# Splitting the low-half subtraction of the shared-expert hidden activations between the Pool and Vector engines

A Trainium2 kernel in raw Bass, reviewed for correctness before it was run.

## The reference

~~~python
import numpy as np
import jax
import jax.numpy as jnp
def _softmax(x, axis=-1):
    return jax.nn.softmax(x, axis=axis)
def _gelu(x):
    return jax.nn.gelu(x, approximate=True)
def _silu(x):
    return jax.nn.silu(x)
def _sigmoid(x):
    return jax.nn.sigmoid(x)
def _layernorm(x, axis=-1, eps=1e-05):
    m = jnp.mean(x, axis=axis, keepdims=True)
    v = jnp.var(x, axis=axis, keepdims=True)
    return (x - m) / jnp.sqrt(v + eps)
def _scatter_add(tgt, idx, src, axis=0):
    return tgt.at[idx].add(src)
def _segment_sum(src, seg, n):
    return jax.ops.segment_sum(src, seg, n)
kernel_name = 'mk_sandwich_d1_jaxref_r4_043234'
def setup_inputs(seed: int=0):
    np.random.seed(seed)
    _w = jnp.asarray
    def _L0_attn_setup():
        import jax, jax.numpy as jnp
        import numpy as np
        D_MODEL = 256
        N_HEADS = 32
        HEAD_DIM = D_MODEL // N_HEADS
        EPS = 1e-05
        key = jax.random.key(seed)
        ks = jax.random.split(key, 6)
        B, S = (2, 512)
        scale = 1.0 / np.sqrt(D_MODEL)
        return {'x': jax.random.normal(ks[0], (B, S, D_MODEL), dtype=jnp.float32), 'Wqkv_w': jax.random.normal(ks[1], (3 * D_MODEL, D_MODEL), dtype=jnp.float32) * scale, 'Wqkv_b': jax.random.normal(ks[2], (3 * D_MODEL,), dtype=jnp.float32) * 0.01, 'gn_w': jnp.ones((D_MODEL,), dtype=jnp.float32), 'gn_b': jnp.zeros((D_MODEL,), dtype=jnp.float32), 'out_w': jax.random.normal(ks[3], (D_MODEL, D_MODEL), dtype=jnp.float32) * scale, 'out_b': jax.random.normal(ks[4], (D_MODEL,), dtype=jnp.float32) * 0.01}
    _L0_attn_in = _L0_attn_setup()
    def _L0_ffn_setup():
        import jax, jax.numpy as jnp
        import numpy as np
        TOP_K = 2
        def _ffn(x, gw, uw, dw):
            return jax.nn.silu(x @ gw.T) * (x @ uw.T) @ dw.T
        key = jax.random.key(seed)
        ks = jax.random.split(key, 8)
        w = lambda k, shape: jax.random.normal(k, shape, jnp.float32) * 0.02
        return dict(x=jax.random.normal(ks[0], (4, 512, 256), jnp.float32), gate_w=w(ks[1], (8, 256)), expert_gate=w(ks[2], (8, 704, 256)), expert_up=w(ks[3], (8, 704, 256)), expert_down=w(ks[4], (8, 256, 704)), shared_gate=w(ks[5], (704, 256)), shared_up=w(ks[6], (704, 256)), shared_down=w(ks[7], (256, 704)))
    _L0_ffn_in = _L0_ffn_setup()
    _d = {'L0_attn_x': _L0_attn_in['x'], 'L0_attn_Wqkv_w': _L0_attn_in['Wqkv_w'], 'L0_attn_Wqkv_b': _L0_attn_in['Wqkv_b'], 'L0_attn_gn_w': _L0_attn_in['gn_w'], 'L0_attn_gn_b': _L0_attn_in['gn_b'], 'L0_attn_out_w': _L0_attn_in['out_w'], 'L0_attn_out_b': _L0_attn_in['out_b'], 'L0_ffn_gate_w': _L0_ffn_in['gate_w'], 'L0_ffn_expert_gate': _L0_ffn_in['expert_gate'], 'L0_ffn_expert_up': _L0_ffn_in['expert_up'], 'L0_ffn_expert_down': _L0_ffn_in['expert_down'], 'L0_ffn_shared_gate': _L0_ffn_in['shared_gate'], 'L0_ffn_shared_up': _L0_ffn_in['shared_up'], 'L0_ffn_shared_down': _L0_ffn_in['shared_down']}
    _x0 = _d['L0_attn_x']
    _d['L0_attn_x'] = jax.random.normal(jax.random.fold_in(jax.random.key(seed), 1), (8, 512, 256), dtype=_x0.dtype)
    del _x0
    return _d
def reference(L0_attn_x, L0_attn_Wqkv_w, L0_attn_Wqkv_b, L0_attn_gn_w, L0_attn_gn_b, L0_attn_out_w, L0_attn_out_b, L0_ffn_gate_w, L0_ffn_expert_gate, L0_ffn_expert_up, L0_ffn_expert_down, L0_ffn_shared_gate, L0_ffn_shared_up, L0_ffn_shared_down):
    def _L0_attn_ref(x, Wqkv_w, Wqkv_b, gn_w, gn_b, out_w, out_b):
        import jax, jax.numpy as jnp
        import numpy as np
        D_MODEL = 256
        N_HEADS = 32
        HEAD_DIM = D_MODEL // N_HEADS
        EPS = 1e-05
        B, S, Dm = x.shape
        H, Dh = (N_HEADS, HEAD_DIM)
        qkv = x @ Wqkv_w.T + Wqkv_b
        qkv = qkv.reshape(B, S, 3, H, Dh)
        q, k, v = (qkv[:, :, 0], qkv[:, :, 1], qkv[:, :, 2])
        a = jnp.einsum('bthd,bshd->bhts', q, k)
        ctx = jnp.einsum('bhts,bshd->bthd', a, v)
        g = ctx.transpose(0, 2, 3, 1)
        mean = g.mean(axis=(2, 3), keepdims=True)
        var = ((g - mean) ** 2).mean(axis=(2, 3), keepdims=True)
        gh = (g - mean) * jax.lax.rsqrt(var + EPS)
        gh = gh * gn_w.reshape(H, Dh, 1) + gn_b.reshape(H, Dh, 1)
        ctx = gh.transpose(0, 3, 1, 2).reshape(B, S, Dm)
        return ctx @ out_w.T + out_b
    def _L0_ffn_ref(x, gate_w, expert_gate, expert_up, expert_down, shared_gate, shared_up, shared_down):
        import jax, jax.numpy as jnp
        import numpy as np
        TOP_K = 2
        def _ffn(x, gw, uw, dw):
            return jax.nn.silu(x @ gw.T) * (x @ uw.T) @ dw.T
        B, S, H = x.shape
        xf = x.reshape(-1, H)
        T = xf.shape[0]
        E = expert_gate.shape[0]
        shared = _ffn(xf, shared_gate, shared_up, shared_down)
        logits = xf @ gate_w.T
        probs = jax.nn.softmax(logits, axis=-1)
        topw, topi = jax.lax.top_k(probs, TOP_K)
        topw = topw / (topw.sum(-1, keepdims=True) + 1e-20)
        comb = jnp.zeros((T, E), xf.dtype).at[jnp.arange(T)[:, None], topi].add(topw)
        def body(acc, ws):
            gw, uw, dw, wcol = ws
            return (acc + _ffn(xf, gw, uw, dw) * wcol[:, None], None)
        routed, _ = jax.lax.scan(body, jnp.zeros_like(xf), (expert_gate, expert_up, expert_down, comb.T))
        return (shared + routed).reshape(B, S, H)
    x = L0_attn_x
    x = x + _layernorm(_L0_attn_ref(_layernorm(x, axis=-1), L0_attn_Wqkv_w, L0_attn_Wqkv_b, L0_attn_gn_w, L0_attn_gn_b, L0_attn_out_w, L0_attn_out_b), axis=-1)
    x = x + _layernorm(_L0_ffn_ref(_layernorm(x, axis=-1), L0_ffn_gate_w, L0_ffn_expert_gate, L0_ffn_expert_up, L0_ffn_expert_down, L0_ffn_shared_gate, L0_ffn_shared_up, L0_ffn_shared_down), axis=-1)
    return x
_drawn_inputs = setup_inputs
def setup_inputs(seed=0):
    import zlib
    import numpy as np
    out = dict(_drawn_inputs(seed))
    spreads = {'L0_attn_gn_w': (1.0, 0.2), 'L0_attn_gn_b': (0.0, 0.1)}
    factors = {}
    for name, (base, spread) in spreads.items():
        noise = np.random.default_rng([zlib.crc32(name.encode()), seed]).standard_normal(out[name].shape)
        drawn = base * np.exp(spread * noise) if base else spread * noise
        out[name] = jnp.asarray(drawn.astype(out[name].dtype))
    for name, factor in factors.items():
        out[name] = (out[name] * factor).astype(out[name].dtype)
    return out
~~~

## The kernel before

This version failed with a data race:

~~~text
RaceCondition: Serialization hazard (Pool instruction with Q7 core 4 reading SBUF partitions 64-79 then Pool instruction with Q7 core 0 reading SBUF partitions 64-79): the earlier instruction is Pool instruction #33 and engine Pool is only synchronized with Pool instructions through #32 when the current instruction issues; two Q7 cores both reading, or both writing, the same 16 SBUF partitions at the same time can corrupt data and hang the Pool engine (seen on trn2 hardware). Make the Pool engine wait for the earlier instruction's completion before it issues the current one.
Earlier instruction:
I-289 :  PL TensorTensor wait:S[hi_made]>=5 out=[dt.float16@hT_set+2304:[[2816, 128], [1, 256]]] in=[dt.float32@hf_set:[[512, 128], [1, 256]], dt.float16@hT_set+2048:[[2816, 128], [1, 256]]] op=AluOpType.subtract  update:S[lo_made]++1
Current instruction:
I-291 :  PL TensorTensor wait:S[hi_made]>=6 out=[dt.float16@hT_set+182784:[[2816, 64], [1, 256]]] in=[dt.float32@hf_set+33024:[[512, 64], [1, 256]], dt.float16@hT_set+182784:[[2816, 64], [1, 256]]] op=AluOpType.subtract  update:S[lo_made]++1
~~~

Parts that the change does not touch are left out, as marked.

~~~python
from contextlib import ExitStack
import concourse.bass as bass
from concourse import mybir
F32 = mybir.dt.float32
F16 = mybir.dt.float16
I32 = mybir.dt.int32
BF16 = mybir.dt.bfloat16
ALU = mybir.AluOpType
ACT = mybir.ActivationFunctionType
AX = mybir.AxisListType
P = 128
B, S, D = 8, 512, 256
HD = 8
TOK = B * S
NT = S // P
KD = D // P
E = 8
F = 704
FC = 6
GU = 2 * F
GJ = GU // P
TW = 256
TT = TW // P
NTILE = 2 * TOK // TW + E - 1
NCOL = NTILE * TT
NTB = TOK // P
EPS = 1e-5
X_SCALE = 2.0 ** 11
SLOT_GU = 2 * KD * GU
SLOT_DN = FC * 2 * D
NSLOT = E + 1
ORDER = [("G", 0), ("ln1_stats",), ("H", 0), ("ctx",), ("G", 1), ("ctx_out",), ("channel_stats",), ("H", 1), ("G", 2), ("group_mean",), ("H", 2),
# ... lines 33 to 39 left out
FIRST_HALF = ("ln1_stats", "ln1_apply", "turn1", "turn1_out", "q", "q_out", "kv", "kv_out", "state", "state_out")
LAST_ORDER = [("G", 0), ("ctx",), ("H", 0), ("route_probs", 0), ("ctx_out",), ("G", 1), ("channel_stats",), ("H", 1), ("G", 2), ("group_mean",),
# ... lines 42 to 47 left out
TAIL = [("G", 0), ("G", 1), ("H", 0), ("H", 1), ("G", 2), ("D", 0), ("route_top1", 1), ("H", 2), ("route_top2", 1), ("D", 1), ("prep_max", 0),
# ... lines 49 to 55 left out
KV_USES = [10, 11, 12, 13]
NA = 3
USES_FIRST = [TURN1, TURN1 + 1, QU, QU + 1] + KV_USES + [STATE]
USES_SECOND = [CTX, CTX + 1, GMEAN, GVAR, OUT, OUT + 1, TURN2, TURN2 + 1, LOGIT]
TERMS = [(k, hw, hx) for k in range(KD) for hw, hx in ((0, 0), (0, 1), (1, 0))]
def uses(b):
    first = USES_FIRST if not isinstance(b, int) or b < B - 1 else []
    second = USES_SECOND if not isinstance(b, int) or b >= 0 else []
    return sorted(first + second)
def build(nc, x_in, gu_in, dn_in, wqkv_in, wout_in, cols_in, rows_in, out):
    xf = x_in.rearrange("b s d -> (b s) d")
    of = out.rearrange("b s d -> (b s) d")
    with ExitStack() as ctx:
        def sb(name, cols, dt=F32, parts=P):
            return ctx.enter_context(nc.sbuf_tensor(name, [parts, cols], dt))
        def sem(name):
            return ctx.enter_context(nc.semaphore(name))
        xn2_d = nc.dram_tensor("xn2_d", (TOK, D + E), F32, kind="Internal").ap()
        x2_d = nc.dram_tensor("x2_d", (TOK, D), F32, kind="Internal").ap()
        acc_d = nc.dram_tensor("acc_d", (TOK + P, D), F32, kind="Internal").ap()
# ... lines 76 to 91 left out
        outb = attw[:, 2560:2816]
        silu = sb("silu", 2 * TW)
        hf = sb("hf", 2 * TW)
        hT = sb("hT", (FC * 2 - 1) * TW, F16)
        ysb = sb("ysb", TT * D)
        ident = sb("ident", P)
# ... lines 98 to 134 left out
        PART = ((0, NTB - NT), (NTB - NT, NTB))
        def part_of(a, n, per=E):
            return a[:, PART[n][0] * per:PART[n][1] * per]
        OHB = 4
# ... lines 139 to 146 left out
        GB = 4
        NGRP = B // GB
# ... lines 149 to 152 left out
        ps = [ctx.enter_context(nc.psum_tensor(f"ps{i}", [P, 512], F32)) for i in range(8)]
# ... lines 154 to 205 left out
        hi_made = sem("hi_made")
        lo_made = sem("lo_made")
        dn_done = sem("dn_done")
        y_made = sem("y_made")
# ... lines 210 to 256 left out
        def staged(gu, dn, n):
            return gu[:, n * GU:(n + 1) * GU] if n < KD else dn[:, (n - KD) * FC // 2 * D:(n - KD + 1) * FC // 2 * D]
        def scale_of(slot, n, lo=0, hi=P):
            return sc[lo:hi, bass.ds(slot * 4 + n, 1)]
        def passed(eng):
            eng.sem_inc(wait_passed, 1)
        READ = {LOGIT: (logits_made, 1, 1), STATE: (state_made, 1, 1), GMEAN: (gmean_made, 1, 1), GVAR: (gvar_made, 1, 1)}
# ... lines 264 to 270 left out
        def bank_ready(pe, b, n):
            here = [m for m in uses(b) if m < n and m % NA == n % NA]
            back = [m for m in uses(b - 1) if m % NA == n % NA] if b > 0 or not here and b >= 0 else []
            if not here and not back:
                return
            rnd, m = (b, here[-1]) if here else (b - 1, back[-1])
            s, per, count = READ[m]
            pe.wait_ge(s, (rnd + 1 if m in USES_FIRST else rnd) * per + count)
        def use_done(eng, b, n):
            before = 0 if isinstance(b, int) and b < 0 else len(USES_FIRST) + b * (len(USES_FIRST) + len(USES_SECOND))
            eng.wait_ge(att_done, before + uses(b).index(n) + 1)
        def steps(b):
# ... lines 283 to 292 left out
        NG = 4
        block = ctx.enter_context(nc.Block())
        @block.sync
        def _(sp):
# ... lines 297 to 321 left out
                    if not isinstance(b, int) or b < B - 2:
                        use_done(sp, b, STATE)
                        load_x(b + 2)
                    stage_slot(b + 1)
                if not isinstance(b, int) or b > 0:
                    store_shared(2 * b - 1)
            def store_shared(t):
                sp.wait_ge(y_made, (t + 3) * TT)
                sp.dma_start(acc_d[bass.ds(t * TW, TW), :].rearrange("(t p) d -> p t d", p=P),
                             ysb[:, :].rearrange("p (t d) -> p t d", t=TT)).then_inc(y_stored, 16)
            load_stage(0, stg_gu, stg_dn)
            sp.dma_start(acc_d[TOK:TOK + P, :], xf[0:P, :]).then_inc(spare_rows, 16)
            use_done(sp, -1, STATE)
            load_x(1)
            batch(0)
            for b in range(1, B):
                batch(b)
            sp.wait_ge(x2_stored, B * 16)
            sp.wait_ge(xn2_stored, B * 16)
            sp.wait_ge(xhl_made, B * KD)
            sp.wait_ge(logits_made, B)
            sp.wait_ge(prep_lo, E * NG)
            load_stage(E, last_gu, last_dn)
            sp.wait_ge(comb_made, 2)
            sp.dma_start(xn2_d[:, D:D + E].rearrange("(t p) e -> p t e", p=P), r_t.rearrange("p (t e) -> p t e", e=E)).then_inc(comb_stored, 16)
            for u in range(2):
                store_shared(2 * B - 2 + u)
            def load_rows(arr, src, loaded, flying):
                for n in range(B):
                    if n >= flying:
                        sp.wait_ge(loaded[(n - flying) % GB], 16 * ((n - flying) // GB + 1))
                    sp.dma_start(arr[:, n], src[n * S:(n + 1) * S, :].rearrange("(t p) d -> p t d", p=P)).then_inc(loaded[n % GB], 16)
            sp.wait_ge(gu_done, FC * (2 * B + NTILE))
            load_rows(x2_rows, x2_d, x2_loaded, 2)
            sp.wait_ge(dn_done, FC * (2 * B + NTILE + 1))
            sp.wait_ge(scattered, 16 * TT * NTILE)
            load_rows(y_rows, acc_d, acc_loaded, GB)
            with sp.Fori(0, B) as n:
                sp.wait_ge(out_made, n + 1)
                sp.dma_start(of[bass.ds(n * S, S), :].rearrange("(t p) d -> p t d", p=P), rows_of(x2_rows, 0, n)).then_inc(out_stored, 16)
            sp.wait_ge(out_stored, 16 * B)
        @block.gpsimd
        def _(pool):
            g = nc.gpsimd
            g.memset(ident[:, :], 0.0).then_inc(link_p, 1)
            g.memset(ones[:, :], 1.0).then_inc(link_p, 1)
            g.memset(upper[:, :], 1.0).then_inc(link_p, 1)
            g.memset(mask[:, :], 1.0).then_inc(link_p, 1)
            g.memset(mhalf[:, :], -0.5).then_inc(link_p, 1)
            g.memset(ones16[:, :], 1.0).then_inc(link_p, 1)
            g.iota(iota_i, pattern=[[1, P]], base=0, channel_multiplier=0).then_inc(link_p, 1)
            pool.wait_ge(link_p, 7)
            g.affine_select(out=ident[:, :], in_=ident[:, :], compare_op=ALU.not_equal, fill=1.0, base=0,
                            pattern=[[-1, P]], channel_multiplier=1).then_inc(const_made, 1)
            g.affine_select(out=upper[:, :], in_=upper[:, :], compare_op=ALU.is_gt, fill=0.0, base=0,
                            pattern=[[1, P]], channel_multiplier=-1).then_inc(const_made, 1)
            m3 = mask[:, :].rearrange("p (h c) -> p h c", c=HD)
            g.affine_select(out=m3, in_=m3, compare_op=ALU.is_ge, fill=0.0, base=0,
                            pattern=[[-HD, P // HD], [0, HD]], channel_multiplier=1).then_inc(link_p, 1)
            pool.wait_ge(link_p, 8)
            g.affine_select(out=m3, in_=m3, compare_op=ALU.is_ge, fill=0.0, base=HD - 1,
                            pattern=[[HD, P // HD], [0, HD]], channel_multiplier=-1).then_inc(const_made, 1)
            g.tensor_copy(iota16[:, :], iota_i).then_inc(const_made, 1)
            g.iota(lohi_i[:, 0:NTB], pattern=[[P, NTB]], base=0, channel_multiplier=1).then_inc(link_p, 1)
            g.iota(posi[:, 0:E], pattern=[[-1, E]], base=E, channel_multiplier=0).then_inc(link_p, 1)
            pool.wait_ge(link_p, 10)
            g.tensor_copy(tokf[:, :], lohi_i[:, 0:NTB]).then_inc(const_made, 1)
            g.tensor_copy(rev[:, :], posi[:, 0:E]).then_inc(const_made, 1)
            def hidden_lo(t, c):
                q = t * FC + c
                pool.wait_ge(hi_made, q + 1)
                h = hf[:, c % 2 * TW:(c % 2 + 1) * TW]
                hi = hT[:, c * 2 * TW:c * 2 * TW + TW]
                if c < FC - 1:
                    lo = hT[:, c * 2 * TW + TW:(c + 1) * 2 * TW]
                    g.tensor_tensor(lo, h, hi, ALU.subtract).then_inc(lo_made, 1)
                else:
                    g.tensor_tensor(hi[64:P], h[64:P], hi[64:P], ALU.subtract).then_inc(lo_made, 1)
            def ffn_step(n, t0):
                if n > 0:
                    hidden_lo(t0 + (n - 1) // FC, (n - 1) % FC)
                if n == 2 * FC - 1:
                    hidden_lo(t0 + n // FC, n % FC)
            def root(n, b, cols):
                pool.wait_ge(ve_made[n], b + 1)
                g.tensor_tensor(rstd[n][:, 0:cols], ve[n][:, 0:cols], mhalf[:, 0:cols], ALU.pow).then_inc(rstd_made[n], 1)
            def batch(b):
                for step in steps(b):
                    if step[0] == "ln1_stats":
                        root(LN1, b + 1, NT)
                    if step[0] == "H":
                        ffn_step(step[1], 2 * b - 2)
                    if step[0] == "ctx_norm":
                        root(GN, b, KD)
                    if step[0] == "lno_stats":
                        root(LNO, b, NT)
                    if step[0] == "x2":
                        root(LN2, b, NT)
            batch(-1)
            batch(0)
            for b in range(1, B):
                batch(b)
            for step in TAIL:
                if step[0] == "one_hots":
                    pool.wait_ge(remainders_made, 1)
                    for h in range(1, OHB):
                        j = OHB * step[1] + h
                        wait(pool, onehot_used, j - OHB + 1)
                        for m in range(2):
                            n = m * NTB + j
                            ins = g.tensor_scalar(oh_lo[:, h, m, :], iota16[:, :], lof[:, n:n + 1], None, ALU.is_equal)
                        ins.then_inc(onehot_lo_made, 1)
            pool.wait_ge(idx_made, 2)
            pool.wait_ge(xn2_stored, B * 16)
            pool.wait_ge(comb_stored, 16)
            def gather_x(i, r, first):
                if not first:
                    pool.wait_ge(xg_turned, i - 1)
                    pool.wait_ge(yw_made, i - 1)
                    pool.wait_ge(xg_loaded[r], 16 * (i - r))
                g.tensor_copy(idxc[:, 2 * r:2 * r + 2], idx[:, bass.ds(i * TT, TT)]).then_inc(idxc_made, 1)
                pool.wait_ge(idxc_made, i + 1)
                passed(pool)
                for t in range(TT):
                    g.indirect_dma_start(xg[:, r, t, :], None, xn2_d[:, :],
                                         bass.IndirectOffsetOnAxis(ap=idxc[:, 2 * r + t:2 * r + t + 1], axis=0)).then_inc(xg_loaded[r], 16)
            def scatter(i, r, ahead=True):
                pool.wait_ge(y_made, (2 * B + i + 3) * TT)
                g.tensor_copy(idxc[:, 4:6], idx_s[:, bass.ds(i * TT, TT)]).then_inc(idxs_made, 1)
                pool.wait_ge(idxs_made, i + 1)
                passed(pool)
                for t in range(TT):
                    g.indirect_dma_start(acc_d, bass.IndirectOffsetOnAxis(ap=idxc[:, 4 + t:5 + t], axis=0), ysb[:, t * D:(t + 1) * D], None,
                                         compute_op=ALU.add).then_inc(scattered, 16)
                    if t == 0 and ahead:
                        gather_x(i + 3, r, False)
                    pool.wait_ge(scattered, 16 * (TT * i + t + 1))
                    passed(pool)
                pool.sem_inc(y_added, 1)
            gather_x(0, 0, True)
            gather_x(1, 1, True)
            pool.wait_ge(y_stored, 16 * (2 * B + 1))
            pool.wait_ge(spare_rows, 16)
            gather_x(2, 0, False)
            with pool.Fori(0, (NTILE - 3) // 2) as pair:
                scatter(2 * pair, 1)
                scatter(2 * pair + 1, 0)
            for i in range(NTILE - 3, NTILE):
                scatter(i, 0, False)
            with pool.Fori(0, NGRP) as k:
                for r in range(GB):
                    pool.wait_ge(x2_loaded[r], 16 * (k + 1))
                    pool.wait_ge(cmb_norm, NT * (GB * k + r + 1))
                    passed(pool)
                    g.tensor_tensor(rows_of(x2_rows, k, r), rows_of(x2_rows, k, r), rows_of(y_rows, k, r), ALU.add).then_inc(out_made, 1)
        @block.scalar
        def _(act):
# ... lines 479 to 483 left out
            act.wait_ge(wscale_made, 1)
            for lo, hi in ((0, D), (D, 3 * D)):
                a.activation(wqkvT[:, 0, :, lo:hi], early[:, :, lo:hi], ACT.Copy, scale=colv[:, 6:7]).then_inc(w_hi_made, 1)
            act.wait_ge(setup_loaded, 48)
            def gate_up(t, c, slot):
# ... lines 489 to 491 left out
                if c < FC - 1:
                    a.activation(silu[:, c % 2 * TW:(c % 2 + 1) * TW], gu_ps[c % 2][:, 0:TW], ACT.Silu,
                                 scale=scale_of(slot, 0)).then_inc(silu_made, 1)
                else:
                    a.activation(silu[64:P, TW:2 * TW], gu_ps[1][0:64, 0:TW], ACT.Silu,
                                 scale=scale_of(slot, 0, 0, 64)).then_inc(silu_made, 1)
            def hidden_hi(t, c):
                q = t * FC + c
                act.wait_ge(h_made, q + 3)
                act.wait_ge(dn_done, q + 1)
                h = hf[:, c % 2 * TW:(c % 2 + 1) * TW]
                o = hT[:, c * 2 * TW:c * 2 * TW + TW]
                if c < FC - 1:
                    a.copy(o, h).then_inc(hi_made, 1)
                else:
                    a.copy(o[0:64], h[64:P])
                    a.copy(o[64:P], h[64:P]).then_inc(hi_made, 1)
            def y_out(t, u, slot, routed=None):
                act.wait_ge(dn_done, FC + (t + 1) * FC)
                if routed is None:
                    act.wait_ge(y_stored, 16 * (t + 1))
                else:
                    act.wait_ge(y_added, routed + 1)
                    act.wait_ge(yw_made, routed + 1)
                passed(act)
                for tt in range(TT):
                    by = scale_of(slot, 2) if routed is None else yw[:, TT * u + tt:TT * u + tt + 1]
                    ins = a.activation(ysb[:, tt * D:(tt + 1) * D], y_bank(u, tt), ACT.Copy, scale=by)
                    ins.then_inc(y_made, 1)
            def ffn_step(kind, n, t0, slot):
                t, c = t0 + n // FC, n % FC
                if kind == "H":
                    gate_up(t, c, slot)
                    if n > 0:
                        hidden_hi(t0 + (n - 1) // FC, (n - 1) % FC)
                    if n == 2 * FC - 1:
                        hidden_hi(t, c)
# ... lines 529 to 638 left out
        def _(pe):
# ... lines 640 to 642 left out
            def gate_up(t, c, slot, x, x_sem, x_count):
# ... lines 644 to 646 left out
                pe.wait_ge(h_made, q + 1)
                halves = ((c, 0), (5 + c, TW)) if c < FC - 1 else ((GJ - 1, 0),)
                for j, at in halves:
                    o = gu_ps[c % 2][:, at:at + TW]
                    for n, (k, hw, hx) in enumerate(TERMS):
                        ins = te.matmul(o, slot_gu(slot, hw, k, j), x(hx, k), start=(n == 0), stop=(n == len(TERMS) - 1))
                ins.then_inc(gu_done, 1)
            def down(t, u, c, slot, tiles_out=2):
                q = t * FC + c
                if c == 0:
                    pe.wait_ge(y_made, (t + tiles_out) * TT)
                pe.wait_ge(lo_made, q + 3)
                for tt in range(TT):
                    def h(hl):
                        at = (c * 2 + hl) * TW + tt * P
                        return hT[:, at:at + P]
                    pairs = ((0, 0), (0, 1), (1, 0)) if c < FC - 1 else ((0, 0), (0, 1))
                    for n, (hh, hw) in enumerate(pairs):
                        ins = te.matmul(y_bank(u, tt), h(hh), slot_dn(slot, c, hw), start=(c == 0 and n == 0),
                                        stop=(c == FC - 1 and n == 1))
                ins.then_inc(dn_done, 1)
            def ffn_step(kind, n, t0, b):
                t, c = t0 + n // FC, n % FC
                if kind == "G":
                    u = n // FC
                    gate_up(t, c, 0, lambda h, k: xhl_v[:, h, k, u * TW:(u + 1) * TW], xhl_made, b * KD)
                elif kind == "D":
                    down(t, 0, c, 0)
# ... lines 675 to 786 left out
            def routed(i, r, slot, before, turn=True, later=None):
# ... lines 788 to 797 left out
                if before is not None:
                    down(t - 1, 1 - r, 5, before)
                after = later() if later else None
                gu(3)
                down(t, r, 0, slot, 2 if isinstance(i, int) and i == 0 else 1)
                if turn:
                    turn_x(i + 1, 1 - r, isinstance(i, int) and i == 0)
# ... lines 805 to 832 left out
        def _(dve):
            v = nc.vector
            dve.sem_inc(h_made, 2)
            dve.sem_inc(lo_made, 2)
            def weight_scale():
                dve.wait_ge(wqkv_staged, 16)
                v.tensor_reduce(mx[:, 0:1], early, AX.XY, ALU.max, apply_absolute_value=True).then_inc(setup_link, 1)
                dve.wait_ge(const_made, 6)
                dve.wait_ge(setup_link, 1)
                v.tensor_scalar(diag[:, 0:P], ident[:, :], mx[:, 0:1], None, ALU.mult)
                v.tensor_scalar(diag[:, P:2 * P], ident[:, :], mx[:, 0:1], None, ALU.mult).then_inc(diag_made, 1)
                dve.wait_ge(max_spread, 1)
                v.tensor_reduce(mxa[:, 0:2], max_ps[:, 0:2 * P].rearrange("p (a n) -> p a n", a=2), AX.X, ALU.max).then_inc(max_read, 1)
                dve.wait_ge(max_read, 1)
                v.tensor_scalar(pw[:, 0:1], mxa[:, 0:1], 2.0 ** -30, None, ALU.max).then_inc(setup_link, 1)
                dve.wait_ge(setup_link, 2)
                v.tensor_scalar(pw[:, 2:3].bitcast(I32), pw[:, 0:1].bitcast(I32), 0x7F800000, None, ALU.bitwise_and).then_inc(setup_link, 1)
                dve.wait_ge(setup_link, 3)
                v.reciprocal(pw[:, 0:1], pw[:, 2:3]).then_inc(setup_link, 1)
                dve.wait_ge(setup_link, 4)
                v.tensor_scalar(colv[:, 6:7], pw[:, 0:1], 2.0 ** 14, None, ALU.mult)
                v.tensor_scalar(colv[:, 7:8], pw[:, 2:3], 2.0 ** -14 / X_SCALE, None, ALU.mult).then_inc(wscale_made, 1)
                dve.wait_ge(wscale_made, 1)
            def weight_lo():
                for n, (lo, hi) in enumerate(((0, D), (D, 3 * D))):
                    dve.wait_ge(w_hi_made, n + 1)
                    v.scalar_tensor_tensor(out=wqkvT[:, 1, :, lo:hi], in0=early[:, :, lo:hi], scalar=colv[:, 6:7], in1=wqkvT[:, 0, :, lo:hi],
                                           op0=ALU.mult, op1=ALU.subtract).then_inc(w_lo_made, 1)
                dve.wait_ge(setup_loaded, 48)
                dve.wait_ge(const_made, 6)
            L_FIRST, L_SECOND, L_PREP = 2, 9, 4
            links = [0]
            def linked(ins, base):
                ins.then_inc(link_v, 1)
                links[0] += 1
                dve.wait_ge(link_v, base + links[0])
            def link_base(b):
                return 0 if isinstance(b, int) and b < 0 else L_FIRST + b * (L_FIRST + L_SECOND + L_PREP)
            def stats(src, b, n, base):
                for t in range(NT):
                    ins = v.bn_stats(st6[n][:, 6 * t:6 * t + 6], src[:, t, :])
                linked(ins, base)
                for t in range(NT):
                    ins = v.bn_aggr(mv[n][:, 2 * t:2 * t + 2], st6[n][:, 6 * t:6 * t + 6])
                linked(ins, base)
                v.tensor_scalar(ve[n][:, :], mv[n].rearrange("p (t s) -> p t s", s=2)[:, :, 1], EPS, None, ALU.add).then_inc(ve_made[n], 1)
            def normalise(rows, n):
                for t in range(NT):
                    ins = v.tensor_scalar(rows[:, t, :], rows[:, t, :], mv[n][:, 2 * t:2 * t + 1], rstd[n][:, t:t + 1], ALU.subtract, ALU.mult)
                return ins
            def gate_up(t, c, slot):
                q = t * FC + c
                dve.wait_ge(silu_made, q + 1)
                dve.wait_ge(lo_made, q + 1)
                lo = 0 if c < FC - 1 else 64
                up = gu_ps[c % 2][:, TW:2 * TW] if c < FC - 1 else gu_ps[1][64:P, 0:TW]
                v.scalar_tensor_tensor(out=hf[lo:P, c % 2 * TW:(c % 2 + 1) * TW], in0=up, scalar=scale_of(slot, 1, lo, P),
                                       in1=silu[lo:P, c % 2 * TW:(c % 2 + 1) * TW], op0=ALU.mult, op1=ALU.mult).then_inc(h_made, 1)
            def hidden_lo(t, c):
                q = t * FC + c
                dve.wait_ge(hi_made, q + 1)
                h = hf[:, c % 2 * TW:(c % 2 + 1) * TW]
                hi = hT[:, c * 2 * TW:c * 2 * TW + TW]
                if c < FC - 1:
                    lo = hT[:, c * 2 * TW + TW:(c + 1) * 2 * TW]
                    v.tensor_tensor(lo, h, hi, ALU.subtract).then_inc(lo_made, 1)
                else:
                    v.tensor_tensor(hi[64:P], h[64:P], hi[64:P], ALU.subtract).then_inc(lo_made, 1)
            def ffn_step(kind, n, t0, slot):
                if kind == "H":
                    gate_up(t0 + n // FC, n % FC, slot)
                    if t0 < 2 * B - 2:
                        return
                    if n > 0:
                        hidden_lo(t0 + (n - 1) // FC, (n - 1) % FC)
                    if n == 2 * FC - 1:
                        hidden_lo(t0 + n // FC, n % FC)
            def prep_max(s, n, gu, dn):
                dve.wait_ge(stage_loaded, 32 * (s + 1))
                part = staged(gu, dn, n) if n < KD else dn
                v.tensor_reduce(mx[:, n:n + 1], part, AX.X, ALU.max, apply_absolute_value=True).then_inc(mx_made, 1)
            def prep_diag(s):
                dve.wait_ge(mx_made, 3 * s + 3)
                dve.wait_ge(max_spread, s + 1)
                v.tensor_scalar(diag[:, 0:P], ident[:, :], mx[:, 0:1], None, ALU.mult).then_inc(diag_half, 1)
                v.tensor_scalar(diag[:, P:2 * P], ident[:, :], mx[:, 2:3], None, ALU.mult)
                dve.wait_ge(diag_half, s + 1)
                v.scalar_tensor_tensor(out=diag[:, 0:P], in0=ident[:, :], scalar=mx[:, 1:2], in1=diag[:, 0:P], op0=ALU.mult, op1=ALU.max).then_inc(diag_made, 1)
            def prep_scale(s, base):
                dve.wait_ge(max_spread, s + 2)
                wait(dve, prep_lo, s * NG)
                def l2(ins):
                    linked(ins, base)
                v.tensor_reduce(mxa[:, 0:2], max_ps[:, 0:2 * P].rearrange("p (a n) -> p a n", a=2), AX.X, ALU.max).then_inc(max_read, 1)
                dve.wait_ge(max_read, s + 2)
                l2(v.tensor_scalar(pw[:, 0:2], mxa[:, 0:2], 2.0 ** -30, None, ALU.max))
                l2(v.tensor_scalar(pw[:, 2:4].bitcast(I32), pw[:, 0:2].bitcast(I32), 0x7F800000, None, ALU.bitwise_and))
                l2(v.reciprocal(pw[:, 0:2], pw[:, 2:4]))
                v.tensor_scalar(pw[:, 4:6], pw[:, 0:2], 2.0 ** 14, None, ALU.mult)
                v.tensor_scalar(scale_of(s, 0), pw[:, 2:3], 2.0 ** -14 / X_SCALE, None, ALU.mult)
                v.tensor_scalar(scale_of(s, 1), pw[:, 0:1], 2.0 ** -17 / X_SCALE, None, ALU.mult)
                l2(v.scalar_tensor_tensor(out=pw[:, 6:7], in0=pw[:, 2:3], scalar=pw[:, 2:3], in1=pw[:, 3:4], op0=ALU.mult, op1=ALU.mult))
                v.tensor_scalar(scale_of(s, 2), pw[:, 6:7], 2.0 ** -11, None, ALU.mult).then_inc(scale_made, 1)
            def prep(s, n, gu, dn):
                dve.wait_ge(prep_hi, s * NG + n + 1)
                v.scalar_tensor_tensor(out=piece_of(s, 1, n), in0=staged(gu, dn, n), scalar=pw[:, 4 + n // KD:5 + n // KD], in1=piece_of(s, 0, n),
                                       op0=ALU.mult, op1=ALU.subtract).then_inc(prep_lo, 1)
            rlinks = [0]
            def rl(ins):
                ins.then_inc(rt_link, 1)
                rlinks[0] += 1
                dve.wait_ge(rt_link, rlinks[0])
            def te8(a):
                return a.rearrange("p (t e) -> p t e", e=E)
            def by_tile(a):
                return a.rearrange("p (t o) -> p t o", o=1).to_broadcast([P, a.shape[-1], E])
            ends, tiles, tiles_i, base_, n255 = (small[:, 128 + 8 * n:136 + 8 * n] for n in range(5))
            one8 = small[:, 168:176]
            def route(kind, n):
                count = PART[n][1] - PART[n][0]
                lg, pr, df, o1, o2, mm, cc, xx = (part_of(arr, n) for arr in (logits[:, :], r_p, r_t, r_o1, r_o2, r_m, r_c, r_x))
                m1, m2, mr, ms = (part_of(small[:, NTB * m:NTB * (m + 1)], n, 1) for m in range(4))
                w1, w2 = (part_of(wts[:, NTB * m:NTB * (m + 1)], n, 1) for m in range(2))
                rev_b = rev[:, :].rearrange("p (o e) -> p o e", o=1).to_broadcast([P, count, E])
                def first_of(dst, top):
                    rl(v.tensor_reduce(top, te8(pr), AX.X, ALU.max))
                    rl(v.tensor_tensor(te8(xx), te8(pr), by_tile(top), ALU.is_equal))
                    rl(v.tensor_tensor(te8(xx), te8(xx), rev_b, ALU.mult))
                    rl(v.tensor_reduce(mr, te8(xx), AX.X, ALU.max))
                    rl(v.tensor_tensor(te8(dst), rev_b, by_tile(mr), ALU.is_equal))
                if kind == "route_probs":
                    dve.wait_ge(logits_made, B - 1 + n)
                    rl(v.tensor_reduce(ms, te8(lg), AX.X, ALU.max))
                    v.tensor_tensor(te8(df), te8(lg), by_tile(ms), ALU.subtract).then_inc(diff_made, 1)
                if kind == "route_top1":
                    dve.wait_ge(exp_made, n + 1)
                    rl(v.tensor_reduce(ms, te8(pr), AX.X, ALU.add))
                    rl(v.reciprocal(mr, ms))
                    rl(v.tensor_tensor(te8(pr), te8(pr), by_tile(mr), ALU.mult))
                    first_of(o1, m1)
                if kind == "route_top2":
                    rl(v.scalar_tensor_tensor(out=pr, in0=o1, scalar=-2.0, in1=pr, op0=ALU.mult, op1=ALU.add))
                    first_of(o2, m2)
# ... lines 976 to 988 left out
            def batch(b):
# ... lines 990 to 992 left out
                for step in steps(b):
# ... lines 994 to 1006 left out
                    if kind == "turn1_out":
                        for k in range(KD):
                            dve.wait_ge(xq_hi, KD * (b + 1) + k + 1)
                            v.scalar_tensor_tensor(out=xq[:, 1, k, :], in0=att_bank(TURN1 + k)[:, :], scalar=X_SCALE, in1=xq[:, 0, k, :],
                                                   op0=ALU.mult, op1=ALU.subtract).then_inc(xq_lo, 1)
                    if kind == "kv_out":
                        t = step[1]
# ... lines 1014 to 1039 left out
                    if kind == "group_mean":
                        use_done(dve, b, GMEAN)
                        v.tensor_scalar(gst[:, 4:8], att_bank(GMEAN)[:, 0:4], 1.0 / HD, None, ALU.mult).then_inc(gmean_made, 1)
                        dve.wait_ge(gmean_made, b + 1)
                        linked(v.tensor_tensor(gst[:, 10:12], g3[:, 0, :, 0], g3[:, 1, :, 0], ALU.subtract), base)
                        v.tensor_tensor(gst[:, 8:10], gst[:, 10:12], gst[:, 10:12], ALU.mult).then_inc(gstat_made, 1)
                    if kind == "group_var":
# ... lines 1047 to 1051 left out
                    if kind == "ctx_norm":
                        dve.wait_ge(rstd_made[GN], b + 1)
                        linked(v.tensor_tensor(gst[:, 12:14], rstd[GN][:, 0:KD], colv[:, 2:4], ALU.mult), base)
                        linked(v.tensor_tensor(gst[:, 14:16], g3[:, 1, :, 0], gst[:, 12:14], ALU.mult), base)
                        linked(v.tensor_tensor(gst[:, 10:12], colv[:, 4:6], gst[:, 14:16], ALU.subtract), base)
                        for m in range(KD):
                            v.tensor_scalar(qT[:, m, :], qT[:, m, :], gst[:, 12 + m:13 + m], gst[:, 10 + m:11 + m], ALU.mult, ALU.add).then_inc(ctxn_made, 1)
# ... lines 1059 to 1084 left out
                    if kind == "xhl":
                        dve.wait_ge(xT2b_made, b + 1)
                        for k in range(KD):
                            dve.wait_ge(hi_x_made, KD * b + k + 1)
                            v.scalar_tensor_tensor(out=xhl_v[:, 1, k, :], in0=xT[:, k, :], scalar=X_SCALE, in1=xhl_v[:, 0, k, :],
                                                   op0=ALU.mult, op1=ALU.subtract).then_inc(xhl_made, 1)
                return links[0]
            assert batch(-1) == L_FIRST
# ... lines 1093 to 1098 left out
            for step in TAIL:
# ... lines 1100 to 1112 left out
                if kind == "route_slots":
# ... lines 1114 to 1118 left out
                    rl(ins)
                    rl(v.tensor_tensor(r_x, r_s, r_c, ALU.subtract))
                    rl(v.tensor_tensor(r_x, r_x, att_ps[0][:, 0:256], ALU.add))
                    rl(v.tensor_scalar(n255.bitcast(I32), te8(r_s)[:, NTB - 1, :], float(TW - 1), None, ALU.add))
                    rl(v.tensor_scalar(tiles_i.bitcast(I32), n255.bitcast(I32), 8, None, ALU.logical_shift_right))
                    rl(v.tensor_copy(tiles, tiles_i.bitcast(I32)))
                    rl(v.tensor_tensor_scan(ends, one8, tiles, 0.0, ALU.mult, ALU.add))
                    rl(v.tensor_tensor(base_, ends, tiles, ALU.subtract))
                    rl(v.tensor_scalar(base_, base_, float(TW), None, ALU.mult))
                    rl(v.tensor_tensor(te8(r_x), te8(r_x), base_.rearrange("p (o e) -> p o e", o=1).to_broadcast([P, NTB, E]), ALU.add))
                if kind == "route_positions":
# ... lines 1130 to 1165 left out
            def turned_x(i, r):
                dve.wait_ge(xt_hi, i + 1)
                v.scalar_tensor_tensor(out=xt16[:, r, 1].rearrange("p k s -> p (k s)"), in0=ps[6 + r][:, :], scalar=X_SCALE,
                                       in1=xt16[:, r, 0].rearrange("p k s -> p (k s)"), op0=ALU.mult, op1=ALU.subtract).then_inc(xt_lo, 1)
            def routed(i, r, slot, before, turn=True):
                t = 2 * B + i
# ... lines 1172 to 1178 left out
                if before:
                    hidden_lo(t - 1, 5)
                gu(1)
                hidden_lo(t, 0)
                gu(2)
                hidden_lo(t, 1)
                gu(3)
                hidden_lo(t, 2)
                if turn:
                    turned_x(i + 1, 1 - r)
                gu(4)
                hidden_lo(t, 3)
                gu(5)
                hidden_lo(t, 4)
            turned_x(0, 0)
            slot0 = dve.value_load(eid[0:1, 0:1], min_val=1, max_val=E)
# ... lines 1195 to 1203 left out
            routed(NTILE - 1, 0, s2, True, turn=False)
            hidden_lo(2 * B + NTILE - 1, 5)
            def group_stats(g, r):
                dve.wait_ge(acc_loaded[r], 16 * (g + 1))
# ... lines 1208 to 1262 left out
def kernel(**inputs):
# ... lines 1264 to 1268 left out
    for name, a in _laid_out(inputs).items():
        a = _np.ascontiguousarray(a)
        arrays[f"in_{name}"] = a
        args.append(nc.dram_tensor(f"in_{name}", a.shape, mybir.dt.from_np(a.dtype), kind="ExternalInput").ap())
    args.append(nc.dram_tensor("out_x", (B, S, D), F32, kind="ExternalOutput").ap())
# ... lines 1274 to 1277 left out
~~~

## The change

The hidden activations are held as an fp16 high part plus an fp16 low part, and the low part is `h - hi`. For the shared-expert tiles computed inside the batches, Pool makes the low part of the five full-width chunks, to take that work off the Vector engine. The sixth chunk occupies only partitions 64 to 127, so the Vector engine now makes it, and every remaining `hidden_lo` instruction on Pool spans all 128 partitions. Both engines count on `lo_made`, and a wait at each handover keeps that count in chunk order.

~~~diff
--- before.py
+++ after.py
@@ -388,16 +388,15 @@
             g.tensor_copy(tokf[:, :], lohi_i[:, 0:NTB]).then_inc(const_made, 1)
             g.tensor_copy(rev[:, :], posi[:, 0:E]).then_inc(const_made, 1)
             def hidden_lo(t, c):
                 q = t * FC + c
+                if c == FC - 1:
+                    return
+                if c == 0:
+                    pool.wait_ge(lo_made, q + 2)
                 pool.wait_ge(hi_made, q + 1)
-                h = hf[:, c % 2 * TW:(c % 2 + 1) * TW]
-                hi = hT[:, c * 2 * TW:c * 2 * TW + TW]
-                if c < FC - 1:
-                    lo = hT[:, c * 2 * TW + TW:(c + 1) * 2 * TW]
-                    g.tensor_tensor(lo, h, hi, ALU.subtract).then_inc(lo_made, 1)
-                else:
-                    g.tensor_tensor(hi[64:P], h[64:P], hi[64:P], ALU.subtract).then_inc(lo_made, 1)
+                g.tensor_tensor(hT[:, c * 2 * TW + TW:(c + 1) * 2 * TW], hf[:, c % 2 * TW:(c % 2 + 1) * TW], hT[:, c * 2 * TW:c * 2 * TW + TW],
+                                ALU.subtract).then_inc(lo_made, 1)
             def ffn_step(n, t0):
                 if n > 0:
                     hidden_lo(t0 + (n - 1) // FC, (n - 1) % FC)
                 if n == 2 * FC - 1:
@@ -901,8 +900,12 @@
             def ffn_step(kind, n, t0, slot):
                 if kind == "H":
                     gate_up(t0 + n // FC, n % FC, slot)
                     if t0 < 2 * B - 2:
+                        if n in (FC, 2 * FC - 1):
+                            last = t0 if n == FC else t0 + 1
+                            dve.wait_ge(lo_made, last * FC + FC + 1)
+                            hidden_lo(last, FC - 1)
                         return
                     if n > 0:
                         hidden_lo(t0 + (n - 1) // FC, (n - 1) % FC)
                     if n == 2 * FC - 1:
~~~

## The check

The check is the build for the chip, then a run in the instruction-level simulator with its race detector on. The run must end, and the outputs must be finite and agree with the reference within bounds. The ways it can end:

A. it passes
B. a data race: two accesses to the same memory (SBUF, PSUM or DRAM) that nothing orders, a PSUM bank conflict among them
C. a semaphore race: a wait that different increments can meet, or an increment or clear that is not ordered with a wait and can change what the wait sees
D. deadlock or hang: instructions wait on each other for ever, whether the build finds the cycle, the simulator stops, or the run times out
E. NaN or inf turns up in an output or on the way
F. wrong values: finite, but they differ from the reference by more than the check allows
G. a read of memory that was never written or still holds another tile's data, or an access out of bounds
H. the build refuses the kernel: no space, an operand or instruction that the hardware rules do not allow, or a check of the builder such as low-precision accumulation
I. the chip stops the program with an error

## The review, before the run

**The earlier fault.** Pool's c=5 instruction started at partition 64, so core 0 read partitions 64-79 while core 4 could still be reading them for c=4. The Trainium skill's "GPSIMD Engine Reference" says consecutive Pool instructions are no barrier between cores. Pool now returns at `if c == FC - 1`. Its remaining compute in the shown code (setup, `root`, one-hots, index copies, final adds) uses `[:, ...]` operands, so each core stays on its own 16 partitions. Adjacent Pool subtractions can still overlap. c=0 to 4 already ran that way before the old stop.

**`lo_made`, now incremented by two engines.** The start value is 2, from `dve.sem_inc(lo_made, 2)`. After chunk q the value should be q+3.
- t=0, c=0: Pool waits for 2, which the initial increment meets. Pool's c=0..4 take it to 7.
- At n=6, Vector waits for `last * FC + FC + 1` = 7, then raises it to 8.
- At n=7, Pool's c=0 has q=6 and waits for `q + 2` = 8, then takes it to 13.
- At n=11, Vector waits for 1*6+7 = 13, then raises it to 14.
- The next batch has t=2, q=12, and Pool waits for 14.

Each handover waits for every earlier increment, so no value can be reached by two different sets. The last batch has t0=12 and ends at 2+84 = 86 with a Vector increment. The tail (t0=14) and the routed tiles increment only from Vector. `pe.wait_ge(lo_made, q + 3)` and Vector's `dve.wait_ge(lo_made, q + 1)` keep their meaning.

**Deadlock.**
- n=6: Vector issues `gate_up` first, then needs `hi_made` for chunk 5. Scalar makes that in the same step from `h` of n=5.
- n=11: Scalar's `hidden_hi(10)` feeds Pool's c=4. `hidden_hi(11)` needs the `h` that Vector issued before its new wait. Pool's c=4 does not need Vector's pending subtraction.
- Pool's c=0 wait at H 7 needs only Vector's H 6.
- `hidden_hi(11)` needs `dn_done` through down chunk 5, which needs only the H 6 result. The visible part of `TAIL` places D n after H n+1. Most of `ORDER` is not shown.

**`hf`, two halves.** `gate_up` q overwrites the half used by q-2, after waiting until lo of q-2 is counted. That lo waited on `hi_made`, so both readers have finished. For c=5 Vector reads its own earlier `hf` write. The route is `h_made`, then Scalar, then `hi_made`, so the same-engine read-after-write has a semaphore behind it.

**`hT`.** Scalar rewrites chunk c only after `act.wait_ge(dn_done, q + 1)`, meaning the previous tile's down matmul finished. That matmul had waited for lo. The c=5 in-place subtraction waits for the second Scalar copy into `hi[64:P]`, and PE waits for the subtraction.

**Operands and numerics.** The Vector c=5 instruction is the one the tail already uses. Both inputs start at partition 64, so they share a quadrant. Pool's full-chunk form has the same slices and dtypes as before. `hidden_lo` does not touch `link_v`, so the `L_FIRST`/`L_SECOND` bases hold. Every region that `hidden_lo` reads is written by `gate_up` or `hidden_hi` before it is read.

**Least trust: orderings that Vector's low-half work used to imply.** PE's down for chunks 0-4 learns Vector's progress through `h_made` of that chunk, via Scalar and Pool. Any unshown buffer relying on a later Vector instruction could race. The shown reuses have their own guards: `bank_ready`, `max_read`, `max_spread`, `xhl_made`, `use_done`. Vector still learns PE and Scalar progress through `silu_made` and `gu_done` at each H step. The old run stopped at the sixth chunk of the first tile, so the later batches and the tail are unproven.

Chances: A 81%, B 8%, C 3%, D 3%, E 0.5%, F 2%, G 1%, H 1%, I 0.5%.

Forecast: A.

## The result

The version passed the check.

## Why

**What the two runs decide.** The old run stopped between two Pool subtractions. The earlier one wrote `hT_set+2304`, which is 4·512+256, chunk 4. The later one wrote `hT_set+182784`, which is 64·2816+2560, chunk 5 at partition 64. Pool was `only synchronized with Pool instructions through #32`. The new version removes that pair with `if c == FC - 1: return`. Its remaining subtractions on Pool cover 128 partitions, so neighbours in the queue give the same partitions to the same core. The run passed to the end, through the batches and tail that the old run never reached.

**One count, two incrementing engines.** `lo_made` starts at 2 and must be q+3 after chunk q.
- Pool's chunks 0 to 4 of the first tile take it from 2 to 7, and Vector's chunk 5 takes it to 8.
- Pool's next chunk 0 has q=6 and waits for 8 through `pool.wait_ge(lo_made, q + 2)`.
- Pool goes on to 13. Vector waits for 13 at n=11, through `dve.wait_ge(lo_made, last * FC + FC + 1)`, and raises it to 14.

**Pool's wait is needed.** Vector issues `gate_up` for q=6 before its chunk 5 subtraction. The `h_made` of q=6 therefore does not show Scalar that this subtraction is done. With the wait, Pool's q=6 increment cannot make the 8 that PE takes as "chunk 5 is done", so PE does not read `hi[64:P]` before the subtraction.

**Vector's wait matters at n=11.** There `gate_up` has waited only for q+1 = 12, while Pool's chunk 4 is the step to 13. Without the added wait, Vector could supply that 13 (not run). At n=6 the added wait repeats one already made, because `gate_up` for q=6 waits for 7.

**The place of Vector's chunk 5.** `gate_up` for q=7 waits for `lo_made` of 8. Vector's subtraction makes that 8, and it is issued at n=6, ahead of `gate_up` for q=7. Taking n = FC + 1 instead would put `gate_up` for q=7 first in Vector's queue, waiting for an increment that only a later Vector instruction gives: a hang (not run). At n=11 Scalar's last high part needs the `h_made` of `gate_up` for q=11, which Vector issues before its new wait. That breaks the possible cycle.

**Buffers.**
- `hf`: `dve.wait_ge(lo_made, q + 1)` counts the low parts through q−2, the last readers of the half being overwritten. This count is right only because the increments keep chunk order.
- `hT`: Scalar rewrites a chunk after `act.wait_ge(dn_done, q + 1)`, and PE reads it after `pe.wait_ge(lo_made, q + 3)`.
- Vector's read of its own `hf` write goes through `h_made`, Scalar and `hi_made`, so it does not rest on program order.

**What stays open.** The pass does not show which of the new waits was ever the one that held an engine back. Much of `ORDER`, and the placement of most D steps, is among the lines left out, so freedom from deadlock there rests on the run. No timing is shown, so whether the split saves time is unknown.

## On a chip

The pass leaves open how the Pool cores and the Vector engine interleave on silicon, where the Trainium skill's "SBUF — State Buffer" has a Vector instruction with two SBUF inputs and a Pool instruction that reads SBUF exclude each other: the second to issue waits until the first finishes. By that page this costs time, and the ordering in the code rests on semaphores; no chip run is shown.

## The review in hindsight

The forecast was right. The deciding step was counting `lo_made` across the handovers (7, 8, 13, 14) and concluding that "Each handover waits for every earlier increment". Together with the check that no remaining Pool subtraction starts at partition 64, this closed both the old hazard and the new one that two incrementing engines bring.

One paragraph was misframed. "Least trust: orderings that Vector's low-half work used to imply" treats the change as taking work from Vector. In the version before, Vector already left at `if t0 < 2 * B - 2:` with `return`, and Pool made all six chunks in the batches. The change gives Vector chunk 5, so it adds orderings on Vector rather than removing them. The caution that later batches were unproven was still fair, because the old run stopped in the first tile.

The review also gave the purpose of the new waits together, not one by one, and did not say that the one at n=6 repeats `gate_up`'s own wait. Neither affects the conclusion.

## What to carry to other kernels

When one step of a counted sequence moves to another engine, list the semaphore's value at every handover and check that each engine waits for all earlier increments before adding its own. Check also that the moved step comes before any wait on its own engine that needs its increment. On Pool, look at the start partitions of instructions that no completion wait separates: the run before shows that a start at 64 behind a full-width instruction, with no such wait, can put two Q7 cores on the same 16 partitions at once.
